# A change to a kernel

A Trainium2 kernel in raw Bass. Each change is traced through the code before it is run; then its result is given, and at the end why.

## The inputs

From the reference program:

~~~python
kernel_name = 'mk_lm_tower_d1_tok_ids1024_r4_6ead93'
~~~

The reference program's inputs, by name, type and shape:

~~~text
x: int32 [4, 1024]
L0_tok_emb_table: float32 [2000, 256]
L0_tok_Wq: float32 [4, 256, 64]
L0_tok_bq: float32 [4, 64]
L0_tok_Wk: float32 [4, 256, 64]
L0_tok_bk: float32 [4, 64]
L0_tok_Wv: float32 [4, 256, 64]
L0_tok_bv: float32 [4, 64]
L0_tok_Wf: float32 [256, 256]
L0_tok_bf: float32 [256]
L0_attn_Wq: float32 [256, 1024]
L0_attn_Wkv: float32 [256, 2048]
L0_attn_Wout: float32 [1024, 256]
L0_attn_b_out: float32 [256]
L0_attn_pos_emb: float32 [64, 64]
L0_ffn_router_w: float32 [8, 256]
L0_ffn_w1: float32 [8, 256, 1024]
L0_ffn_w2: float32 [8, 1024, 256]
~~~

## The kernel

This version passes the check below. Parts that the changes do not touch are left out, as marked.

~~~python
from contextlib import ExitStack
import concourse.bass as bass
from concourse import mybir
F32 = mybir.dt.float32
I32 = mybir.dt.int32
U32 = mybir.dt.uint32
ALU = mybir.AluOpType
ACT = mybir.ActivationFunctionType
AX = mybir.AxisListType.X
ds = bass.ds
P = 128
B, S, D = 4, 1024, 256
R = B * S
T = S // P
NT = R // P
KC = D // P
HB = 512
H1, DH = 4, 64
H2 = 16
NPAIR = B * H2 // 2
EPS = 1e-5
TMAX = DH
E, FF, TOPK = 8, 1024, 2
NR = R * TOPK
FC = FF // P
class Count:
    def __init__(self, eng, sem, base=0):
        self.eng, self.sem, self.base, self.n = eng, sem, base, 0
    def inc(self, instruction):
        self.n += 1
        instruction.then_inc(self.sem, 1)
    def link(self, instruction):
        self.inc(instruction)
        self.eng.wait_ge(self.sem, self.base + self.n)
def bcast(ap, shape):
    return ap.to_broadcast(shape)
# ... lines 37 to 49 left out
def token_stage(nc, keep, ids, emb, pos, wq, bq, wk, bk, wv, bv, wf, bf, b_out):
    with ExitStack() as ctx:
        def sb(name, shape, dt=F32):
            return ctx.enter_context(nc.sbuf_tensor(name, shape, dt))
        def sem(name):
            return ctx.enter_context(nc.semaphore(name))
# ... lines 56 to 73 left out
        work = [ctx.enter_context(nc.psum_tensor(f"work1_{i}", [P, HB], F32)) for i in range(2)]
        score = [ctx.enter_context(nc.psum_tensor(f"score1_{i}", [P, S], F32)) for i in range(2)]
        zp = ctx.enter_context(nc.psum_tensor("zp1", [P, S], F32))
# ... lines 77 to 91 left out
        n_act = sum(j[3] == "act" for j in jobs)
        n_dve = len(jobs) - n_act
        nb = len(work)
        def done_before(j, who):
            return sum(k[3] == who for k in jobs[:j])
        def first(name):
            return next(j for j, k in enumerate(jobs) if k[0] == name)
# ... lines 99 to 116 left out
        def _(pool):
            pool.wait_ge(s_ids, 16)
            for b in range(B):
                for t in range(b * T, (b + 1) * T):
                    pool.indirect_dma_start(rows[:, t, :], None, emb,
                                            bass.IndirectOffsetOnAxis(ap=ids_sb[:, t:t + 1], axis=0)).then_inc(s_gather, 16)
                pool.wait_ge(s_gather, 16 * (b + 1) * T)
                pool.sem_inc(s_batch, 1)
# ... lines 125 to 142 left out
                def head_max(h):
                    for t in range(T):
                        k = h * T + t
                        dve.wait_ge(s_score, b * H1 * T + k + 1)
                        nc.vector.reduce_max(mx[:, t:t + 1], score[k % 2][:, :], AX).then_inc(s_mx, 1)
                        dve.wait_ge(s_mx, b * H1 * T + k + 1)
                        nc.vector.tensor_scalar(nmx[:, h % 2, t:t + 1], mx[:, t:t + 1], -0.25, None, ALU.mult).then_inc(s_max, 1)
                def head_values(h):
                    dve.wait_ge(s_exp, b * H1 * T + (h + 1) * T)
                    dve_links.link(nc.vector.reciprocal(rsum[:, :], ssum[:, h % 2, :]))
                    nc.vector.tensor_tensor(
                        vs[:, h % 2, :, :], v[:, :, h * DH:(h + 1) * DH],
                        rsum[:, :].rearrange("p (t o) -> p t o", o=1).to_broadcast([P, T, DH]), ALU.mult).then_inc(s_vs, 1)
# ... lines 156 to 165 left out
                def norm(i, src, dst, done):
                    def root(last):
                        last.then_inc(s_var, 1)
                        dve.wait_ge(s_root, b * 3 + i + 1)
                    layernorm_rows(nc, dve_links.link, done, src, dst, T, stats, mv, rstd, root, lambda: nc.vector.tensor_copy(rstd[:, 0:1], stats[:, T - 1, 0:1]))
# ... lines 171 to 191 left out
                def empty(j, dst, func=ACT.Copy, **kw):
                    act.wait_ge(s_tr, b * n_act + done_before(j, "act") + 1)
                    nc.scalar.activation(dst, work[j % nb][:, :], func, **kw).then_inc(s_xT, 1)
# ... lines 195 to 218 left out
                def root(i):
                    act.wait_ge(s_var, b * 3 + i + 1)
                    nc.scalar.activation(rstd[:, :], mv[:, :, 1], ACT.Sqrt, bias=keep.eps[:, :]).then_inc(s_root, 1)
# ... lines 222 to 235 left out
                def bank(j):
                    k = j - nb
                    if k >= 0:
                        who = jobs[k][3]
                        pe.wait_ge(s_xT if who == "act" else s_v,
                                   b * (n_act if who == "act" else n_dve) + done_before(k, who) + 1)
                    return work[j % nb]
                def full(j, last):
                    last.then_inc(s_tr if jobs[j][3] == "act" else s_vp, 1)
                def transposes(j, src, c, h):
                    w = bank(j)
                    for i in range(4):
                        last = nc.tensor.transpose(w[:, i * P:(i + 1) * P],
                                                   src[:, 4 * h + i, c * P:(c + 1) * P], keep.ident[:, :])
                    full(j, last)
# ... lines 251 to 270 left out
                def scores(h, t):
                    k = h * T + t
                    if k >= 2:
                        pe.wait_ge(s_exp, b * H1 * T + k - 1)
                    for n in range(2):
                        last = nc.tensor.matmul(score[k % 2][:, n * HB:(n + 1) * HB], kT[:, h, t * P:(t + 1) * P],
                                                qT[:, h // 2, n * HB:(n + 1) * HB], start=True, stop=True)
                    last.then_inc(s_score, 1)
                def products(t):
                    for n in range(2):
                        for e in range(2):
                            last = nc.tensor.matmul(zp[e * DH:(e + 1) * DH, n * HB:(n + 1) * HB], vs[:, e, t, :],
                                                    probs[:, e, t, n * HB:(n + 1) * HB], start=(t == 0), stop=(t == T - 1))
                    last.then_inc(s_z, 1)
                def back(g):
                    pe.wait_ge(s_zc, b * 2 + g + 1)
                    for h in range(2):
                        j = first("back") + 2 * g + h
                        w = bank(j)
                        for i in range(4):
                            t = 4 * h + i
                            last = nc.tensor.transpose(w[:, i * P:(i + 1) * P], xT[:, g, t * P:(t + 1) * P], keep.ident[:, :])
                        full(j, last)
# ... lines 294 to 329 left out
PER, RISE = 5, 2
BLOCKS = (TMAX // RISE)
TAIL = BLOCKS * PER
BODY = S - TAIL
def hinge_blocks():
    out = []
    l = 1
    while True:
        a0 = next((a for a in range(BLOCKS) if 0.61 * PER * (a + 1) + 0.3 > RISE * a + l), BLOCKS)
        a1 = (TMAX - 1 - l) // RISE
        if a0 > a1:
            return out
        out.append((l, a0, a1 + 1))
        l += 1
HINGES = hinge_blocks()
N_RELU = 4
POOL = [n for n in range(1, 18) if n % 2]
N_POOL = len(POOL)
CHECK_AT = 2
GROUPS = T
RING = 4
NBANK = 6
SLOTS = 4
def cope_tables():
    import numpy as np
    low = RISE * (np.arange(TAIL) // PER)
    most = np.full(TAIL, 1e30, np.float32)
    for a in range(BLOCKS):
        covered = max((l for l, a0, a1 in HINGES if a0 <= a < a1), default=0)
        if RISE * a + covered < TMAX - 1:
            most[a * PER:(a + 1) * PER] = covered + 1
    return np.stack([(0.5 * (np.arange(TAIL) + 1) - low).astype(np.float32), most])
def cope_stage(nc, keep, a, saved):
    with ExitStack() as ctx:
        def sb(name, shape, dt=F32):
            return ctx.enter_context(nc.sbuf_tensor(name, shape, dt))
        def sem(name):
            return ctx.enter_context(nc.semaphore(name))
# ... lines 368 to 384 left out
        f = [sb(f"f{i}", [P, T, TAIL]) for i in range(2)]
        relu = [sb(f"relu{i}", [P, T * PER * max(a1 - a0 for l, a0, a1 in HINGES[i::N_RELU])]) for i in range(N_RELU)]
        pieces = sb("pieces", [P, T, TAIL])
        table = sb("table", [P, 2, TAIL])
# ... lines 389 to 392 left out
        slope, bend = sb("slope", [P, T, TMAX]), sb("bend", [P, T, TMAX])
# ... lines 394 to 397 left out
        bank = [ctx.enter_context(nc.psum_tensor(f"bank{i}", [P, HB], F32)) for i in range(NBANK)]
        pv = ctx.enter_context(nc.psum_tensor("pv", [P, S], F32))
# ... lines 400 to 406 left out
        s_part, s_padd, s_dadd = sem("hinge_for_pool"), sem("hinge_added_by_pool"), sem("hinge_added_by_dve")
# ... lines 408 to 412 left out
        def tail_jobs(s):
            return [("tail", s, i, "act") for i in range(3)] + [("ent", s, 0, "act")]
        def pair_jobs(s):
            return [[("pq", s, h, "act") for h in range(2)], [("pk", s, h, "act") for h in range(2)],
                    [("pv", s, h, "act") for h in range(2)], [("vtr", s, h, "act") for h in range(2)]]
        def body_jobs(m):
            first = [0, 2, 5, 8, 11, 14, 16, 16, 16]
            return range(first[m], first[m + 1])
# ... lines 421 to 443 left out
        def is_job(x):
            return x[0] != "PV"
        pro = [j for g in pro_plan for j in g]
        turn = [j for p in body_plan for g in p for j in g if is_job(j)]
        pad = -len(turn) % NBANK
        index = {}
        counts = {"act": 0, "dve": 0}
        last_of_bank = {}
        info = {}
        def place(part, jobs, first):
            n = {"act": 0, "dve": 0}
            pos = first
            for i, j in enumerate(jobs):
                n[j[3]] += 1
                info[(part, j)] = (pos % NBANK, n[j[3]], last_of_bank.get(pos % NBANK))
                last_of_bank[pos % NBANK] = (part, j)
                pos += 1
                if part == "turn" and i == len(jobs) // 2:
                    pos += pad
            return n
        n_pro = place("pro", pro, -len(pro))
        n_turn = place("turn", turn, 0)
        assert [j[3] for j in pro[-NBANK:]] == [j[3] for j in turn[-NBANK:]]
        class Place:
            def __init__(self, eng, part, it):
                self.eng, self.part, self.it = eng, part, it
            def at(self, who, n, part=None):
                part = part or self.part
                if part == "pro":
                    return n
                return n_pro[who] + self.it * n_turn[who] + n
            def job(self, j):
                return info[(self.part, j)]
            def head(self, sem, s, per, n):
                n += s * per + (per if sem in (s_pvm, s_es, s_copied, s_zero) else 0)
                assert n > 0
                self.eng.wait_ge(sem, n if self.part == "pro" else self.it * (SLOTS * per) + n)
        def pe_take(w, j):
            b, _, before = w.job(j)
            if before is None and w.part == "pro":
                return bank[b]
            part, prev = before
            who, n = prev[3], info[before][1]
            if part == w.part:
                w.eng.wait_ge(s_ra if who == "act" else s_rd, w.at(who, n))
            else:
                total = (n_pro if part == "pro" else n_turn)[who]
                w.eng.wait_ge(s_ra if who == "act" else s_rd, w.at(who, n - total))
            return bank[b]
        def pe_need(w, part, j):
            who, n = j[3], info[(part, j)][1]
            w.eng.wait_ge(s_ra if who == "act" else s_rd, w.at(who, n, part))
        def pe_job(w, j, b_of):
            kind, s, i, who = j
            ps = pe_take(w, j)
            if kind in ("pq", "pk", "pv"):
                x = ("pq", "pk", "pv").index(kind)
                for c in range(KC):
                    last = nc.tensor.matmul(ps[:, :], w_in[:, x, c, :], hT[:, c, ds(b_of * S + i * HB, HB)],
                                            start=(c == 0), stop=(c == KC - 1))
            elif kind == "vtr":
                pe_need(w, w.part, ("pv", s, 1, "act"))
                for n in range(4):
                    last = nc.tensor.transpose(ps[:, n * P:(n + 1) * P], vT[:, (4 * i + n) * P:(4 * i + n + 1) * P], ident[:, :])
            elif kind == "tail":
                for n, t in enumerate(range(3 * i, min(3 * i + 3, T))):
                    last = nc.tensor.matmul(ps[:, n * TAIL:(n + 1) * TAIL], q[s][:, t * P:(t + 1) * P], k[s][:, 0:TAIL],
                                            start=True, stop=True)
            elif kind == "ent":
                for t in range(T):
                    last = nc.tensor.matmul(ps[:, t * TMAX:(t + 1) * TMAX], q[s][:, t * P:(t + 1) * P], pos[:, :],
                                            start=True, stop=True)
            elif kind == "body":
                t, h = divmod(i, 2)
                last = nc.tensor.matmul(ps[:, 0:BODY // 2], q[s][:, t * P:(t + 1) * P],
                                        k[s][:, TAIL + h * (BODY // 2):TAIL + (h + 1) * (BODY // 2)], start=True, stop=True)
            elif kind == "row":
                for n in range(4):
                    last = nc.tensor.matmul(ps[DH:DH + 1, n * P:(n + 1) * P], shift[s % 2][:, 4 * i + n:4 * i + n + 1],
                                            ident[:, :], start=True, stop=True)
            elif kind == "tt":
                part, half = divmod(i, 2)
                c0, c1 = (0, P) if part == 0 else (P, TAIL)
                for n in range(4):
                    last = nc.tensor.transpose(ps[0:c1 - c0, n * P:(n + 1) * P], f[s % 2][:, 4 * half + n, c0:c1], ident[:, :])
            elif kind == "sT":
                m, h = divmod(i, 2)
                last = nc.tensor.matmul(ps[:, :], k[s][:, m * P:(m + 1) * P], q[s][:, h * HB:(h + 1) * HB], start=True, stop=True)
            elif kind == "sum":
                for t in range(T):
                    last = nc.tensor.matmul(ps[:, t:t + 1], esum[:, t * P:(t + 1) * P], one[:, :], start=True, stop=True)
            elif kind == "out":
                for n in range(2):
                    t = 2 * i + n
                    last = nc.tensor.matmul(ps[:, n * D:(n + 1) * D], prod[:, t * P:(t + 1) * P], wout[s][:, :], start=True, stop=True)
            last.then_inc(s_fa if who == "act" else s_fd, 1)
            return last
        block = ctx.enter_context(nc.Block())
        def pair_place(it, s):
            if s < 2:
                n = it * 2 + 1
            else:
                n = ((it + 1) % (NPAIR // 2)) * 2
            return n // (H2 // 2), n % (H2 // 2)
        @block.tensor
        def _(pe):
            pe.wait_ge(s_const, 16 * 3)
            pe.wait_ge(s_set, N_SET2)
            w = Place(pe, "pro", 0)
            for g in pro_plan:
                for j in g:
                    if j[0] == "pq" and j[2] == 0:
                        pe.wait_ge(s_w, 48)
                    if j[0] == "tail" and j[2] == 0:
                        pe_need(w, "pro", ("pk", 0, 1, "act"))
                    pe_job(w, j, 0)
            with pe.Fori(0, NPAIR // 2) as it:
                w = Place(pe, "turn", it)
                for s in range(SLOTS):
                    for gi, g in enumerate(body_plan[s]):
                        for j in g:
                            if j[0] == "PV":
                                p = j[2]
                                pe_need(w, "turn", ("sT", s, 4 * p + 3, "act") if p else ("tt", s, 3, "act"))
                                if p == 0:
                                    w.head(s_copied, s, 1, 0)
                                for h in range(2):
                                    for e in range(2):
                                        last = nc.tensor.matmul(pv[e * DH:(e + 1) * DH, h * HB:(h + 1) * HB], v[s][:, 2 * p + e, :],
                                                                ex[(2 * p + e) % RING][:, h * HB:(h + 1) * HB],
                                                                start=(p == 0), stop=(p == T // 2 - 1))
                                last.then_inc(s_pvm, 1)
                                continue
                            if j[0] == "row" and j[2] == 0:
                                w.head(s_m, s, 1, 1)
                            if j[0] == "tt" and j[2] == 0:
                                w.head(s_xt, s, 1, 1)
                            if j[0] == "sT" and j[2] == 2:
                                pe_need(w, "turn", ("row", s, 1, "act"))
                            if j[0] == "pq" and j[2] == 0:
                                pe.wait_ge(s_w, it * (2 * 48) + 48 * (2 + s // 2))
                            if j[0] == "tail" and j[2] == 0:
                                if s % 2 == 0:
                                    pe_need(w, "turn", ("pk", (s + 2) % SLOTS, 1, "act"))
                                w.head(s_zero, s, 1, 0)
                            if j[0] == "out" and j[2] == 0:
                                pe.wait_ge(s_wo, it * (2 * 64) + 64 * (1 + s // 2))
                            if j[0] == "sum":
                                w.head(s_es, s, T - 1, T - 1)
                                w.head(s_copied, s, 1, 1)
                            b_of = pe.snap(pair_place(it, s)[0]) if j[0] in ("pq", "pk", "pv") else 0
                            pe_job(w, j, b_of)
        def act_read(w, j):
            b, n, _ = w.job(j)
            w.eng.wait_ge(s_fa, w.at("act", n))
            return bank[b]
        def act_job(w, j):
            kind, s, i, _ = j
            ps = act_read(w, j)
            half = slice(i % 2 * HB, (i % 2 + 1) * HB)
            if kind in ("pq", "pk"):
                dst, scale = (q, 1.0) if kind == "pq" else (k, DH ** -0.5)
                for e in range(2):
                    last = nc.scalar.activation(dst[s + e][0:DH, half], ps[e * DH:(e + 1) * DH, :], ACT.Copy, scale=scale)
            elif kind == "pv":
                last = nc.scalar.activation(vT[:, half], ps[:, :], ACT.Copy)
            elif kind == "vtr":
                for e in range(2):
                    last = nc.scalar.activation(v[s + e][:, 4 * i:4 * i + 4, :],
                                                ps[:, :].rearrange("p (n d) -> p n d", n=4)[:, :, e * DH:(e + 1) * DH], ACT.Copy)
            elif kind == "tail":
                t0, t1 = 3 * i, min(3 * i + 3, T)
                src = ps[:, 0:(t1 - t0) * TAIL].rearrange("p (t c) -> p t c", t=t1 - t0)
                nc.scalar.activation(gate[:, t0:t1, :], src, ACT.Tanh, scale=0.5)
                last = nc.scalar.activation(f[s % 2][:, t0:t1, :], src, ACT.Copy)
            elif kind == "ent":
                last = nc.scalar.activation(ent[s % 2][:, :, :], ps[:, :].rearrange("p (t c) -> p t c", t=T), ACT.Copy)
            elif kind == "row":
                last = nc.scalar.activation(q[s][DH:DH + 1, half], ps[DH:DH + 1, :], ACT.Copy)
            elif kind == "tt":
                if i < 2:
                    last = nc.scalar.activation(ex[0][:, half], ps[:, :], ACT.Copy)
                else:
                    last = nc.scalar.activation(ex[1][0:TAIL - P, half], ps[0:TAIL - P, :], ACT.Copy)
            elif kind == "sT":
                m = i // 2
                last = nc.scalar.activation(ex[m % RING][:, half], ps[:, :], ACT.Exp)
            last.then_inc(s_ra, 1)
        def groups_of_hinges(m):
            cuts = [0, 0, 3, 6, 9, 13, 18, len(HINGES), len(HINGES)]
            return range(cuts[m], cuts[m + 1])
        N_PART = N_POOL + 1
        OWN = [n for n in range(1, len(HINGES)) if n not in POOL]
        N_DVE = len(OWN)
        def buffer_free(w, s, n):
            p, before = n - N_RELU, 0
            if p < 0:
                if w.part == "pro":
                    return
                before = 1
                p = max(x for x in range(len(HINGES)) if x % N_RELU == n % N_RELU)
            if p == 0:
                w.head(s_part, s - before, N_PART, 1)
            elif p in POOL:
                w.head(s_padd, s - before, N_POOL, POOL.index(p) + 1)
            else:
                w.head(s_dadd, s - before, N_DVE, OWN.index(p) + 1)
        def act_hinges(w, s, m):
            for n in groups_of_hinges(m):
                l, a0, a1 = HINGES[n]
                if n == 0:
                    w.head(s_p, s, 1, 1)
                buffer_free(w, s, n)
                cols = (a1 - a0) * PER
                nc.scalar.activation(relu[n % N_RELU][:, 0:T * cols].rearrange("p (t c) -> p t c", t=T),
                                     above[:, :, a0 * PER:a1 * PER], ACT.Relu, bias=keep.minus[:, l:l + 1]).then_inc(s_relu, 1)
        def act_check(w, s):
            w.head(s_over, s, 1, 1)
            w.head(s_gate, s, 1, 1)
            nc.scalar.activation(gate[:, :, :], above[:, :, :], ACT.Relu, scale=-1.0, accum_out=breach[:, s % 2, 0:1]).then_inc(s_seen, 1)
            w.head(s_seen, s, 3, 1)
            nc.scalar.activation(gate[:, :, :], over[:, :, :], ACT.Relu, accum_out=breach[:, s % 2, 1:2]).then_inc(s_seen, 1)
            w.head(s_seen, s, 3, 2)
            nc.scalar.activation(gate[:, :, 0], above[:, :, TAIL - 1], ACT.Relu, scale=-1.0, bias=lack[:, :],
                                 accum_out=breach[:, s % 2, 2:3]).then_inc(s_seen, 1)
        def ring_free(w, s, m):
            w.head(s_pvm, s, T // 2, (m - RING) // 2 + 1)
            w.head(s_es, s, T - 1, max(m - RING, 1) if m >= RING else m + 1 - RING)
        def tail_exp(w, s):
            w.head(s_m, s, 1, 1)
            for t in range(T):
                last = nc.scalar.activation(f[s % 2][:, t, :], f[s % 2][:, t, :], ACT.Exp, bias=nmax[s % 2][:, t:t + 1])
            last.then_inc(s_xt, 1)
        @block.scalar
        def _(act):
            act.wait_ge(s_set, N_SET2)
            w = Place(act, "pro", 0)
            for gi, g in enumerate(pro_plan):
                for j in g:
                    if j[3] == "act":
                        if j[0] == "tail" and j[1] == 1 and j[2] == 0:
                            act.wait_ge(s_gate, 1)
                            act.wait_ge(s_seen, 3)
                        act_job(w, j)
                if gi:
                    act_hinges(w, 0, gi - 1)
                if gi - 1 == CHECK_AT:
                    act_check(w, 0)
            tail_exp(w, 0)
            with act.Fori(0, NPAIR // 2) as it:
                w = Place(act, "turn", it)
                for s in range(SLOTS):
                    for gi, g in enumerate(body_plan[s]):
                        for j in g:
                            if j[0] == "PV" or j[3] != "act":
                                continue
                            if j[2] % 2 == 0 and (j[0] == "sT" or j[0] == "tt"):
                                ring_free(w, s, j[2] // 2)
                            if j[0] == "tail" and j[2] == 0:
                                act_hinges(w, s + 1, GROUPS - 2)
                            if j[0] == "tail" and j[2] == 0:
                                w.head(s_gate, s, 1, 2)
                                w.head(s_seen, s, 3, 6)
                            if j[0] == "tt" and j[2] == 2:
                                w.eng.wait_ge(s_ra, w.at("act", w.job(("sT", s, 3, "act"))[1]))
                            act_job(w, j)
                            if j[0] == "tail" and j[2] == 2:
                                w.head(s_pvm, s, T // 2, T // 2)
                                n = info[("turn", ("out", (s - 1) % SLOTS, 3, "dve"))][1]
                                act.wait_ge(s_rd, w.at("dve", n if s else n - n_turn["dve"]))
                                nc.scalar.activation(prod[:, :], pv[:, :], ACT.Copy).then_inc(s_copied, 1)
                        if gi != GROUPS - 2:
                            act_hinges(w, s + 1, gi)
                        if gi == CHECK_AT:
                            act_check(w, s + 1)
                    tail_exp(w, s + 1)
        def low_of(tab, a0, a1, l):
            first = RISE * a0 + l
            return tab[:, :, first:RISE * (a1 - 1) + l + 1:RISE].rearrange("p t (a o) -> p t a o", o=1)\
                .to_broadcast([P, T, a1 - a0, PER])
        def blocks(ap, a0, a1):
            return ap[:, :, a0 * PER:a1 * PER].rearrange("p t (a r) -> p t a r", r=PER)
        def dve_first(w, s, part, link):
            e = s % 2
            if part == 0:
                w.eng.wait_ge(s_ra, after_copy(w, s, ("tail", s % SLOTS, 2, "act")))
                if s:
                    w.head(s_seen, s, 3, 0)
                    w.head(s_over, s, 1, 0)
                link(nc.vector.tensor_tensor_scan(above[:, :, :].rearrange("p t c -> p (t c)"),
                                                  carry[:, :, :].rearrange("p t c -> p (t c)"),
                                                  gate[:, :, :].rearrange("p t c -> p (t c)"), 0.0, ALU.mult, ALU.add))
                nc.vector.scalar_tensor_tensor(above[:, :, :], above[:, :, :], 0.5,
                                               table[:, 0:1, :].to_broadcast([P, T, TAIL]), ALU.mult, ALU.add).then_inc(s_p, 1)
            else:
                w.head(s_p, s, 1, 1)
                w.head(s_prep, s, 3, 3)
                link(nc.vector.tensor_tensor(blocks(gate, 0, BLOCKS), blocks(above, 0, BLOCKS), low_of(slope, 0, BLOCKS, 0), ALU.mult))
                nc.vector.tensor_tensor(f[e][:, :, :], f[e][:, :, :], gate[:, :, :], ALU.add).then_inc(s_gate, 1)
                w.head(s_gate, s, 1, 1)
        N_FIRST = 2
        def after_copy(w, s, j):
            if w.part == "pro":
                return w.at("act", info[("pro", j)][1])
            return w.at("act", info[("turn", j)][1] - (n_turn["act"] if s == 1 else 0))
        def dve_hinges(w, s, m, link):
            for n in groups_of_hinges(m):
                l, a0, a1 = HINGES[n]
                cols = (a1 - a0) * PER
                w.head(s_relu, s, len(HINGES), n + 1)
                line = relu[n % N_RELU][:, 0:T * cols]
                by_block = line.rearrange("p (t a r) -> p t a r", t=T, r=PER)
                if n not in OWN:
                    nc.vector.tensor_tensor(by_block if n else blocks(pieces, a0, a1), by_block,
                                            low_of(bend, a0, a1, l), ALU.mult).then_inc(s_part, 1)
                else:
                    link(nc.vector.tensor_tensor(by_block, by_block, low_of(bend, a0, a1, l), ALU.mult))
                    nc.vector.tensor_tensor(f[s % 2][:, :, a0 * PER:a1 * PER], f[s % 2][:, :, a0 * PER:a1 * PER],
                                            line.rearrange("p (t c) -> p t c", t=T), ALU.add).then_inc(s_dadd, 1)
                    w.head(s_dadd, s, N_DVE, OWN.index(n) + 1)
        def dve_full(w, j):
            b, n, _ = w.job(j)
            w.eng.wait_ge(s_fd, w.at("dve", n))
            return bank[b]
        def dve_job(w, j, rows_at=None):
            kind, s, i, _ = j
            ps = dve_full(w, j)
            if kind == "body":
                t, h = divmod(i, 2)
                last = nc.vector.reduce_max(bmax[:, t, h:h + 1], ps[:, 0:BODY // 2], AX)
            elif kind == "sum":
                last = nc.vector.reciprocal(rcol[:, :], ps[:, 0:T])
            elif kind == "out":
                for n in range(2):
                    row = rows[:, ds(rows_at[n], 1), :].rearrange("p o d -> p (o d)")
                    last = nc.vector.scalar_tensor_tensor(row, ps[:, n * D:(n + 1) * D], rcol[:, 2 * i + n:2 * i + n + 1], row,
                                                          ALU.mult, ALU.add)
            last.then_inc(s_rd, 1)
        def dve_last(w, s, link):
            e = s % 2
            w.head(s_padd, s, N_POOL, N_POOL)
            link(nc.vector.tensor_tensor(f[e][:, :, :], f[e][:, :, :], pieces[:, :, :], ALU.add))
            w.head(s_seen, s, 3, 3)
            nc.vector.tensor_tensor(found[:, :], found[:, :], breach[:, e, :], ALU.add)
            link(nc.vector.tensor_reduce(tmax[:, :], f[e][:, :, :], AX, ALU.max))
            w.eng.wait_ge(s_rd, w.at("dve", w.job(("body", s % SLOTS, 2 * T - 1, "dve"))[1]))
            link(nc.vector.tensor_tensor(bm[:, :], bmax[:, :, 0], bmax[:, :, 1], ALU.max))
            link(nc.vector.tensor_tensor(bm[:, :], bm[:, :], ent[e][:, :, TMAX - 1], ALU.add))
            link(nc.vector.tensor_tensor(bm[:, :], bm[:, :], tmax[:, :], ALU.max))
            link(nc.vector.tensor_scalar(nmax[e][:, :], bm[:, :], -1.0, None, ALU.mult))
            nc.vector.tensor_tensor(shift[e][:, :], ent[e][:, :, TMAX - 1], bm[:, :], ALU.subtract).then_inc(s_m, 1)
        N_LAST = 6
        per_head = N_FIRST + N_DVE + N_LAST
        @block.vector
        def _(dve):
            for s in range(SLOTS):
                nc.vector.memset(q[s][DH:P, :], 0.0).then_inc(s_set, 1)
                nc.vector.memset(k[s][DH:P, :], 0.0).then_inc(s_ones, 1)
            for ap, val in ((one[:, :], 1.0), (zero[:, :], 0.0), (slope[:, :, TMAX - 1:TMAX], 0.0),
                            (found[:, :], 0.0), (pos[DH:P, :], 0.0),
                            (lack[:, :], float(TMAX - 1 - RISE * (BLOCKS - 1)))):
                nc.vector.memset(ap, val).then_inc(s_set, 1)
            nc.vector.memset(carry[:, :, :], 1.0).then_inc(s_ones, 1)
            dve.wait_ge(s_ones, SLOTS + 1)
            for s in range(SLOTS):
                nc.vector.memset(k[s][DH:DH + 1, :], 1.0).then_inc(s_set, 1)
            nc.vector.memset(carry[:, :, 0:1], 0.0).then_inc(s_set, 1)
            dve.wait_ge(s_const, 16 * 3)
            dve.wait_ge(s_set, N_SET2)
            w = Place(dve, "pro", 0)
            chain = Count(dve, s_c)
            for gi, g in enumerate(pro_plan):
                if gi:
                    for j in g:
                        if j[3] == "dve":
                            dve_job(w, j)
                    if gi <= 2:
                        dve_first(w, 0, gi - 1, chain.link)
                    dve_hinges(w, 0, gi - 1, chain.link)
            dve_last(w, 0, chain.link)
            dve_first(w, 1, 0, chain.link)
            assert chain.n == per_head + 1
            with dve.Fori(0, NPAIR // 2) as it:
                w = Place(dve, "turn", it)
                for s in range(SLOTS):
                    chain = Count(dve, s_c, it * (SLOTS * per_head) + (s + 1) * per_head + 1)
                    for gi, g in enumerate(body_plan[s]):
                        for j in g:
                            if j[0] == "body":
                                dve_job(w, j)
                        if gi == 0:
                            dve_first(w, s + 1, 1, chain.link)
                        dve_hinges(w, s + 1, gi, chain.link)
                        if gi == GROUPS - 2:
                            dve_last(w, s + 1, chain.link)
                    dve_first(w, s + 2, 0, chain.link)
                    if s == 0:
                        dve.wait_ge(s_saved, 16)
                    for j in body_plan[s][-1]:
                        if j[0] == "sum":
                            dve_job(w, j)
                            w.eng.wait_ge(s_rd, w.at("dve", w.job(j)[1]))
                        elif j[0] == "out":
                            dve_job(w, j, [dve.snap(((it * 2 + s // 2) // (H2 // 2)) * T + 2 * j[2] + n) for n in range(2)])
            nc.vector.tensor_reduce(keep.excess[:, :], found[:, :], AX, ALU.max).then_inc(s_rev, 1)
            dve.wait_ge(s_rev, 1)
        @block.gpsimd
        def _(pool):
            def prepare(w, s):
                e = s % 2
                w.eng.wait_ge(s_ra, after_copy(w, s, ("ent", s % SLOTS, 0, "act")))
                if w.part == "turn":
                    w.head(s_dadd, s, N_DVE, 0)
                nc.gpsimd.tensor_tensor(slope[:, :, 0:TMAX - 1], ent[e][:, :, 1:TMAX], ent[e][:, :, 0:TMAX - 1],
                                        ALU.subtract).then_inc(s_prep, 1)
                w.head(s_prep, s, 3, 1)
                nc.gpsimd.tensor_tensor(bend[:, :, 1:TMAX], slope[:, :, 1:TMAX], slope[:, :, 0:TMAX - 1],
                                        ALU.subtract).then_inc(s_prep, 1)
                w.head(s_prep, s, 3, 2)
                nc.gpsimd.tensor_tensor(blocks(f[e], 0, BLOCKS), blocks(f[e], 0, BLOCKS), low_of(ent[e], 0, BLOCKS, 0),
                                        ALU.add).then_inc(s_prep, 1)
            def pool_hinges(w, s):
                w.head(s_p, s, 1, 1)
                if w.part == "turn":
                    w.head(s_seen, s, 3, 0)
                nc.gpsimd.tensor_tensor(over[:, :, :], above[:, :, :], table[:, 1:2, :].to_broadcast([P, T, TAIL]),
                                        ALU.subtract).then_inc(s_over, 1)
                for m in range(GROUPS):
                    for n in groups_of_hinges(m):
                        if n not in POOL:
                            continue
                        l, a0, a1 = HINGES[n]
                        i = POOL.index(n)
                        w.head(s_part, s, N_PART, i + 2)
                        if i:
                            w.head(s_padd, s, N_POOL, i)
                        cols = slice(a0 * PER, a1 * PER)
                        nc.gpsimd.tensor_tensor(pieces[:, :, cols], pieces[:, :, cols],
                                                relu[n % N_RELU][:, 0:T * (a1 - a0) * PER].rearrange("p (t c) -> p t c", t=T),
                                                ALU.add).then_inc(s_padd, 1)
                    if m and w.part == "turn":
                        add_exp(w, s - 1, m)
            def add_exp(w, s, m):
                w.eng.wait_ge(s_ra, w.at("act", info[("turn", ("tt", s, 3, "act") if m == 1 else ("sT", s, 2 * m + 1, "act"))][1]))
                if m == 1:
                    n = info[("turn", ("sum", (s - 1) % SLOTS, 0, "dve"))][1]
                    w.eng.wait_ge(s_rd, w.at("dve", n if s else n - n_turn["dve"]))
                    nc.gpsimd.tensor_tensor(esum[:, :], ex[0][:, :], ex[1][:, :], ALU.add).then_inc(s_es, 1)
                else:
                    w.head(s_es, s, T - 1, m - 1)
                    nc.gpsimd.tensor_tensor(esum[:, :], esum[:, :], ex[m % RING][:, :], ALU.add).then_inc(s_es, 1)
            pool.wait_ge(s_set, N_SET2)
            pool.wait_ge(s_const, 16 * 3)
            pool.sem_inc(s_zero, 1)
            pool.sem_inc(s_copied, 1)
            pool.sem_inc(s_pvm, T // 2)
            pool.sem_inc(s_es, T - 1)
            prepare(Place(pool, "pro", 0), 0)
            pool_hinges(Place(pool, "pro", 0), 0)
            with pool.Fori(0, NPAIR // 2) as it:
                w = Place(pool, "turn", it)
                for s in range(SLOTS):
                    prepare(w, s + 1)
                    pool_hinges(w, s + 1)
                    pool.wait_ge(s_ra, w.at("act", info[("turn", ("sT", s, 2 * T - 1, "act"))][1]))
                    w.head(s_es, s, T - 1, T - 1)
                    z = zero[DH:DH + 1, 0:1].to_broadcast([1, S])
                    nc.gpsimd.tensor_tensor(q[s][DH:DH + 1, :], z, z, ALU.add).then_inc(s_zero, 1)
                    w.head(s_zero, s, 1, 1)
        def weights_used(s):
            if s == 2:
                return info[("turn", ("pv", 2, 1, "act"))][1]
            return info[("pro", ("pv", 0, 1, "act"))][1] - n_pro["act"]
        @block.sync
        def _(sp):
            sp.dma_start(saved.rearrange("(t p) d -> p t d", p=P), rows[:, :, :]).then_inc(s_saved, 16)
            sp.dma_start(pos[0:DH, :], a["L0_attn_pos_emb"]).then_inc(s_const, 16)
            sp.dma_start(table[:, :, :].rearrange("p a c -> p (a c)"), a["tables"].rearrange("a c -> (a c)").partition_broadcast(P)).then_inc(s_const, 16)
            sp.dma_start(keep.minus[:, :], a["minus"].partition_broadcast(P)).then_inc(s_const, 16)
            wq_r = a["L0_attn_Wq"].rearrange("(c p) n -> p c n", p=P)
            wkv_r = a["L0_attn_Wkv"].rearrange("(c p) n -> p c n", p=P)
            def pair_weights(col):
                for x, src, c in ((0, wq_r, col), (1, wkv_r, col), (2, wkv_r, col + H2 * DH)):
                    sp.dma_start(w_in[:, x, :, :], src[:, :, ds(c, P)]).then_inc(s_w, 16)
            def out_weights(even, odd, s):
                for e, at in enumerate((even, odd)):
                    for half in (slice(0, DH), slice(DH, P)):
                        sp.dma_start(wout[s + e][half, :], a["L0_attn_Wout"][ds(at, DH), :]).then_inc(s_wo, 16)
            pair_weights(0)
            out_weights(0, DH, 0)
            with sp.Fori(0, NPAIR // 2) as it:
                w = Place(sp, "turn", it)
                for s in (0, 2):
                    _, hp = pair_place(it, s)
                    col, odd = sp.snap(hp * P), sp.snap(hp * P + DH)
                    sp.wait_ge(s_ra, w.at("act", weights_used(s)))
                    pair_weights(col)
                    sp.wait_ge(s_ra, w.at("act", info[("turn", ("row", s, 1, "act"))][1]))
                    out_weights(col, odd, (s + 2) % SLOTS)
            sp.wait_ge(s_saved, 16)
            sp.wait_ge(s_wo, 64 * (NPAIR + 1))
            sp.wait_ge(s_w, 48 * (NPAIR + 1))
N_SET2 = 2 * SLOTS + 6 + 1
def verdict_stage(nc, keep):
    with ExitStack() as ctx:
        line = ctx.enter_context(nc.psum_tensor("line", [1, P], F32))
        low = ctx.enter_context(nc.sbuf_tensor("lowest", [1, 2], F32))
        s_line, s_low, s_is, s_flag = (ctx.enter_context(nc.semaphore(x)) for x in
                                       ("breach_in_line", "lowest_found", "breach_judged", "flag_set"))
        block = ctx.enter_context(nc.Block())
        @block.tensor
        def _(pe):
            nc.tensor.matmul(line[:, :], keep.excess[:, :], keep.ident[:, :], start=True, stop=True).then_inc(s_line, 1)
        @block.vector
        def _(dve):
            dve.wait_ge(s_line, 1)
            nc.vector.tensor_reduce(low[:, 0:1], line[:, :], AX, ALU.max).then_inc(s_low, 1)
            dve.wait_ge(s_low, 1)
            nc.vector.tensor_scalar(low[:, 1:2], low[:, 0:1], 0.0, None, ALU.is_gt).then_inc(s_is, 1)
            dve.wait_ge(s_is, 1)
            nc.vector.tensor_copy(keep.flag[:, :], low[:, 1:2]).then_inc(s_flag, 1)
            dve.wait_ge(s_flag, 1)
def general_cope_stage(nc, keep, a, saved):
    with ExitStack() as ctx:
        def sb(name, shape, dt=F32):
            return ctx.enter_context(nc.sbuf_tensor(name, shape, dt))
        def sem(name):
            return ctx.enter_context(nc.semaphore(name))
        rows, hT, ident = keep.rows, keep.hT, keep.ident
        w_in, wout = sb("gw_in", [P, 3, KC, P]), sb("gwout", [P, D])
        pos, number = sb("gpos", [DH, TMAX]), sb("gnumber", [P, TMAX])
        q, k = [sb(f"gq{e}", [DH, S]) for e in range(2)], [sb(f"gk{e}", [DH, S]) for e in range(2)]
        vT, v = sb("gvT", [P, S]), sb("gv", [P, T, P])
        qt, ent, slope = sb("gqt", [DH, P]), sb("gent", [P, TMAX]), sb("gslope", [P, TMAX])
        gate, p, f, part, ones = (sb(n, [P, S]) for n in ("ggate", "gp", "gf", "gpart", "gones"))
        prob, probT = sb("gprob", [P, S]), sb("gprobT", [P, T, P])
        top, ntop, total, recip = (sb(n, [P, 1]) for n in ("gtop", "gntop", "gtotal", "grecip"))
        o, oT = sb("go", [P, P]), sb("goT", [P, P])
        bank = [ctx.enter_context(nc.psum_tensor(f"gbank{i}", [P, HB], F32)) for i in range(8)]
        s_const, s_w, s_set = sem("g_consts_in"), sem("g_weights_in"), sem("g_set")
        s_pj, s_pjc, s_vt, s_vc = sem("g_projected"), sem("g_qkv_copied"), sem("g_v_turned"), sem("g_v_copied")
        s_qt, s_sc, s_cp, s_f, s_c = sem("g_q_tile"), sem("g_scores"), sem("g_scores_copied"), sem("g_max"), sem("g_dve_chain")
        s_ex, s_nr, s_tp, s_tc = sem("g_exp"), sem("g_normalised"), sem("g_probs_turned"), sem("g_probsT_copied")
        s_o, s_oc, s_at, s_ac = sem("g_product"), sem("g_product_copied"), sem("g_product_turned"), sem("g_productT_copied")
        s_y, s_add = sem("g_out"), sem("g_added")
        block = ctx.enter_context(nc.Block())
        PB = H2 // 2
        CHAIN = 5 + 3 * (TMAX - 1) + 3
        @block.sync
        def _(sp):
            flag = sp.value_load(keep.flag[0:1, 0:1], min_val=0, max_val=1)
            with sp.If(flag == 1):
                sp.dma_start(pos[:, :], a["L0_attn_pos_emb"]).then_inc(s_const, 16)
                sp.dma_start(number[:, :], a["number"].partition_broadcast(P)).then_inc(s_const, 16)
                sp.dma_start(rows[:, :, :], saved.rearrange("(t p) d -> p t d", p=P)).then_inc(s_const, 16)
                wq_r = a["L0_attn_Wq"].rearrange("(c p) n -> p c n", p=P)
                wkv_r = a["L0_attn_Wkv"].rearrange("(c p) n -> p c n", p=P)
                with sp.Fori(0, B) as b:
                    with sp.Fori(0, PB) as hp:
                        col = sp.snap(hp * P)
                        colv = sp.snap(hp * P + H2 * DH)
                        sp.wait_ge(s_add, (b * PB + hp) * T)
                        sp.dma_start(w_in[:, 0, :, :], wq_r[:, :, ds(col, P)]).then_inc(s_w, 16)
# ... lines 1007 to 1139 left out
def route_stage(nc, keep, a, xp):
    with ExitStack() as ctx:
        def sb(name, shape, dt=F32):
            return ctx.enter_context(nc.sbuf_tensor(name, shape, dt))
        def sem(name):
            return ctx.enter_context(nc.semaphore(name))
# ... lines 1146 to 1158 left out
        before, total = sb("before", [P, NT, E]), sb("total", [P, NT, E])
# ... lines 1160 to 1165 left out
        work = [ctx.enter_context(nc.psum_tensor(f"work3_{i}", [P, HB], F32)) for i in range(4)]
        plog = ctx.enter_context(nc.psum_tensor("plog", [P, HB], F32))
        pcount = [ctx.enter_context(nc.psum_tensor(f"pcount{i}", [P, HB], F32)) for i in range(2)]
# ... lines 1169 to 1174 left out
        def _(sp):
            with nc.allow_non_contiguous_dma(reason="the router's weights, transposed: 8 KB"):
                for c in range(KC):
                    sp.dma_start(rw[:, c, :], a["L0_ffn_router_w"][:, c * P:(c + 1) * P].rearrange("e p -> p e")).then_inc(s_in, 16)
# ... lines 1179 to 1201 left out
                def root(last):
                    last.then_inc(s_var, 1)
                    dve.wait_ge(s_root, b + 1)
# ... lines 1205 to 1248 left out
        def _(act):
            with act.Fori(0, B) as b:
                act.wait_ge(s_var, b + 1)
                nc.scalar.activation(rstd[:, :], mv[:, :, 1], ACT.Sqrt, bias=keep.eps[:, :]).then_inc(s_root, 1)
                for i in range(4):
                    c, h = divmod(i, 2)
                    act.wait_ge(s_tr, b * 4 + i + 1)
                    nc.scalar.activation(nT[:, c, h * HB:(h + 1) * HB], work[i][:, :], ACT.Copy).then_inc(s_nT, 1)
                act.wait_ge(s_e, b + 1)
                nc.scalar.activation(ratio[:, :], diff[:, :], ACT.Exp).then_inc(s_ed, 1)
# ... lines 1259 to 1282 left out
def expert_stage(nc, keep, a, xp, yp):
    with ExitStack() as ctx:
        def sb(name, shape, dt=F32):
            return ctx.enter_context(nc.sbuf_tensor(name, shape, dt))
        def sem(name):
            return ctx.enter_context(nc.semaphore(name))
        CR = NR // E
        CT = CR // P
# ... lines 1291 to 1296 left out
        pt = [ctx.enter_context(nc.psum_tensor(f"pt{i}", [P, HB], F32)) for i in range(2)]
        ph = [ctx.enter_context(nc.psum_tensor(f"ph{i}", [P, HB], F32)) for i in range(3)]
        py = [ctx.enter_context(nc.psum_tensor(f"py{i}", [P, HB], F32)) for i in range(3)]
# ... lines 1300 to 1302 left out
        NH, NY = FC * CR // HB, CT // 2
# ... lines 1304 to 1308 left out
            def load(e, i):
                at = slice(e, e + 1) if isinstance(e, int) else ds(e, 1)
                sp.dma_start(x[i][:, :, :], xv[at].rearrange("o p t d -> p (o t) d")).then_inc(s_in[i], 16)
                sp.dma_start(w1[i][:, :, :], a["L0_ffn_w1"][at].rearrange("o (c p) f -> p (o c) f", p=P)).then_inc(s_in[i], 16)
                sp.dma_start(w2[i][:, :, :], a["L0_ffn_w2"][at].rearrange("o (c p) f -> p (o c) f", p=P)).then_inc(s_in[i], 16)
# ... lines 1314 to 1321 left out
        def _(pool):
            with pool.Fori(0, E // 2) as it:
                for i in range(2):
                    e = pool.snap(it * 2 + i)
                    pool.wait_ge(s_ys, it * (2 * NY) + (i + 1) * NY)
                    pool.dma_start(yv[ds(e, 1)].rearrange("o p t d -> p (o t) d"), y[i][:, :, :]).then_inc(s_out, 16)
            pool.wait_ge(s_out, 16 * E)
# ... lines 1329 to 1358 left out
        def _(act):
            with act.Fori(0, E // 2) as it:
                for i in range(2):
                    nh, ny = it * (2 * NH) + i * NH, it * (2 * NY) + i * NY
                    act.wait_ge(s_y, ny)
                    for j in range(NH):
                        f, h = divmod(j, CR // HB)
                        act.wait_ge(s_h, nh + j + 1)
                        nc.scalar.activation(hT[:, f, h * HB:(h + 1) * HB], ph[j % 3][:, :], ACT.Gelu).then_inc(s_g, 1)
        @block.vector
        def _(dve):
            with dve.Fori(0, E // 2) as it:
                for i in range(2):
                    nx, ny = it * 8 + i * 4, it * (2 * NY) + i * NY
                    for j in range(4):
                        c, h = divmod(j, 2)
                        dve.wait_ge(s_tr, nx + j + 1)
                        nc.vector.tensor_copy(xT[:, c, h * HB:(h + 1) * HB], pt[j % 2][:, :]).then_inc(s_xT, 1)
                    dve.wait_ge(s_out, it * 32 + max(i - 1, 0) * 16)
                    for j in range(NY):
                        dve.wait_ge(s_y, ny + j + 1)
                        nc.vector.tensor_copy(y[i][:, 2 * j:2 * j + 2, :], py[j % 3][:, :].rearrange("p (k d) -> p k d", k=2)).then_inc(s_ys, 1)
def combine_stage(nc, keep, yp, out):
    with ExitStack() as ctx:
        RG = 6
        got = [ctx.enter_context(nc.sbuf_tensor(f"got{i}", [P, TOPK, D], F32)) for i in range(RG)]
        s_got = [ctx.enter_context(nc.semaphore(f"gathered{i}")) for i in range(RG)]
        s_sum, s_first, s_out = (ctx.enter_context(nc.semaphore(x)) for x in ("summed", "first_added", "out_written"))
        block = ctx.enter_context(nc.Block())
        @block.gpsimd
        def _(pool):
            for t in range(NT):
                if t >= RG:
                    pool.wait_ge(s_sum, t - RG + 1)
                for i in range(TOPK):
                    pool.indirect_dma_start(got[t % RG][:, i, :], None, yp,
                                            bass.IndirectOffsetOnAxis(ap=keep.place[:, i, t:t + 1], axis=0)).then_inc(s_got[t % RG], 16)
        @block.vector
        def _(dve):
            for t in range(NT):
                dve.wait_ge(s_got[t % RG], 32 * (t // RG + 1))
                row = keep.rows[:, t, :]
                nc.vector.scalar_tensor_tensor(row, got[t % RG][:, 0, :], keep.weight[:, 0, t:t + 1], row, ALU.mult, ALU.add).then_inc(s_first, 1)
                dve.wait_ge(s_first, t + 1)
                nc.vector.scalar_tensor_tensor(row, got[t % RG][:, 1, :], keep.weight[:, 1, t:t + 1], row, ALU.mult, ALU.add).then_inc(s_sum, 1)
        @block.sync
        def _(sp):
            for t in range(0, NT, 4):
                sp.wait_ge(s_sum, t + 4)
                sp.dma_start(out[t * P:(t + 4) * P, :].rearrange("(t p) d -> p t d", p=P), keep.rows[:, t:t + 4, :]).then_inc(s_out, 16)
            sp.wait_ge(s_out, 16 * (NT // 4))
class Keep:
    pass
def program(nc, a, out, dbg=None):
    with ExitStack() as ctx:
        def sb(name, shape, dt=F32):
            return ctx.enter_context(nc.sbuf_tensor(name, shape, dt))
# ... lines 1416 to 1422 left out
        with nc.sbuf_tensor("hT", [P, KC, R], F32) as keep.hT:
# ... lines 1424 to 1427 left out
            saved = nc.dram_tensor("saved_rows", [R, D], F32, kind="Internal").ap()
# ... lines 1429 to 1432 left out
            if dbg:
                with nc.semaphore("dbgs") as s, nc.Block() as block:
                    @block.sync
                    def _(sp):
                        sp.dma_start(dbg["acc"].rearrange("(t p) d -> p t d", p=P), keep.rows[:, :, :]).then_inc(s, 16)
                        sp.dma_start(dbg["ex"], keep.excess[:, :]).then_inc(s, 16)
                        sp.dma_start(dbg["hT"], keep.hT[:, :, :]).then_inc(s, 16)
                        sp.wait_ge(s, 48)
        keep.place = sb("place", [P, TOPK, NT], I32)
        keep.weight = sb("weight", [P, TOPK, NT])
        xp = nc.dram_tensor("sorted_rows", [NR, D], F32, kind="Internal").ap()
        yp = nc.dram_tensor("sorted_results", [NR, D], F32, kind="Internal").ap()
# ... lines 1445 to 1447 left out
FORCE = 0
def constants(nc, keep):
    with nc.semaphore("zeros_set") as s_zero, nc.semaphore("const_set") as s_set, nc.Block() as block:
        @block.gpsimd
        def _(pool):
            nc.gpsimd.memset(keep.ident[:, :], 0.0).then_inc(s_zero, 1)
            nc.gpsimd.memset(keep.eps[:, :], EPS).then_inc(s_zero, 1)
            pool.wait_ge(s_zero, 2)
            nc.gpsimd.affine_select(out=keep.ident[:, :], in_=keep.ident[:, :], compare_op=ALU.not_equal, fill=1.0,
                                    base=0, pattern=[[-1, P]], channel_multiplier=1).then_inc(s_set, 1)
            pool.wait_ge(s_set, 1)
DEBUG = False
def kernel(**inputs):
# ... lines 1461 to 1478 left out
    for name, v in arrays.items():
        feed[f"in_{name}"] = v
        aps[name] = nc.dram_tensor(f"in_{name}", v.shape, I32 if v.dtype.kind == "i" else F32, kind="ExternalInput").ap()
    out = nc.dram_tensor("out_rows", [R, D], F32, kind="ExternalOutput").ap()
    dbg = None
    if DEBUG:
        dbg = {"rows": nc.dram_tensor("dbg_rows", [R, D], F32, kind="ExternalOutput").ap(),
               "hT": nc.dram_tensor("dbg_hT", [P, KC, R], F32, kind="ExternalOutput").ap(),
               "ex": nc.dram_tensor("dbg_ex", [P, 1], F32, kind="ExternalOutput").ap(),
               "acc": nc.dram_tensor("dbg_acc", [R, D], F32, kind="ExternalOutput").ap()}
# ... lines 1489 to 1492 left out
~~~

## The check

Each version is built for the chip and then run in the instruction-level simulator with its race detector on. The run must end, and the outputs must be finite and agree with the reference within bounds. A version can fail by a data race, a semaphore race, a deadlock, NaN or inf, wrong values, a read of memory that it has not written, or a refusal by the build. The simulator fills memory that was never written with NaN and refuses most reads of bytes that still belong to an earlier tile. The race detector takes semaphore waits and drains, with what follows from them, as order. Queue order serves between TensorE's matmuls and transposes, except in the row-tile case below; on another engine it does not order a compute instruction's write after an earlier compute instruction's read, whatever the distance. It also counts as data races, when nothing orders them, two engines on one PSUM bank and 32-partition quadrant, reads included; two matmuls from different row tiles of one tiling mode into one bank and quadrant; and two Pool instructions in which different Q7 cores both read or both write the same 16 partitions, the cores being counted from each operand's start partition. A wait on an engine's compute instruction covers its earlier compute instructions. Most reads of SBUF or PSUM bytes last written under another tensor's name are refused, padding included.

## Change 1, to the kernel above

~~~diff
--- before.py
+++ after.py
@@ -630,7 +630,7 @@
                 last = nc.scalar.activation(ex[m % RING][:, half], ps[:, :], ACT.Exp)
             last.then_inc(s_ra, 1)
         def groups_of_hinges(m):
-            cuts = [0, 0, 3, 6, 9, 13, 18, len(HINGES), len(HINGES)]
+            cuts = [0, 3, 5, 8, 11, 15, 19, len(HINGES), len(HINGES)]
             return range(cuts[m], cuts[m + 1])
         N_PART = N_POOL + 1
         OWN = [n for n in range(1, len(HINGES)) if n not in POOL]
@@ -817,8 +817,9 @@
                     for j in g:
                         if j[3] == "dve":
                             dve_job(w, j)
-                    if gi <= 2:
-                        dve_first(w, 0, gi - 1, chain.link)
+                    if gi == 1:
+                        dve_first(w, 0, 0, chain.link)
+                        dve_first(w, 0, 1, chain.link)
                     dve_hinges(w, 0, gi - 1, chain.link)
             dve_last(w, 0, chain.link)
             dve_first(w, 1, 0, chain.link)
~~~

### Trace

1. Hunk 1 alters `cuts` in `groups_of_hinges`. This moves hinges between groups 0..6 for ACT (`act_hinges`), DVE (`dve_hinges`) and Pool (`pool_hinges`). It touches `relu`, `pieces`, `f`, `bend`, `s_relu`, `s_part`, `s_padd` and `s_dadd`. Hunk 2 moves `dve_first(w, 0, 1, ...)` in the DVE prologue from gi 2 to gi 1, which touches `gate`, `f[0]`, `slope`, `s_prep` and `s_gate`.

2. Is each hinge still issued once and in order? For `HINGES`, a0 is the first a with 1.05a + 3.35 > l, and a1 = (63-l)//2. At l=23, a0=19 and a1=20. At l=24, a0=20 and a1=19, so the list ends with 23 hinges, n=0..22. The new groups are 0-2, 3-4, 5-7, 8-10, 11-14, 15-18, 19-22 and empty. The sequence 0..22 is intact, so the counts n+1, `POOL.index(n)+1` and `OWN.index(n)+1` keep their meaning. N_DVE is 22-9=13, unchanged.

3. Group 0 was empty and now holds 0, 1, 2. Is `bend` ready when DVE reads it there? In the turn, gi 0 runs `dve_first(w, s + 1, 1, ...)` before `dve_hinges(w, s + 1, gi, ...)`, and it waits `w.head(s_prep, s, 3, 3)`. In the prologue, hinges of group 0 run at gi 1. Without hunk 2 they would precede that wait; with it, part 1 comes first. Closed by the `s_prep` wait.

4. Prologue part 1 directly after part 0: it reads `above` after `w.head(s_p, s, 1, 1)`, meaning s_p>=1. It overwrites `gate`, which the scan read; `link` waited for that scan. `f[0]` was copied by the tails, covered by the `s_ra` wait, then added to by Pool's third prepare instruction, covered by s_prep>=3. The closing `w.head(s_gate, s, 1, 1)` precedes hinge 2's add to `f[0]`. The chain still counts two links, so the assert on `chain.n` holds.

5. Can DVE at prologue gi 1 hang on `s_prep`? Prepare waits the `ent` copy of head 0. `pro_plan` is left out, so its group is not printed; `tail_jobs` puts `ent` straight after the three tails, and part 0 already waits for tail 2 at gi 1. DVE drains the bodies of its group before the wait. ACT's hinges 0-2 need only s_p, since `buffer_free` returns for n<4 in "pro". Hinge 4, which needs s_part>=1, comes after ACT's gi 2 jobs. No printed line forms a cycle.

6. Relu buffers in the turn: at gi 0, ACT writes buffers 0, 1, 2 for head s+1. The previous users are n=20, 21, 22, all in OWN, so `w.head(s_dadd, s - before, ...)` waits 10+1, 11+1 and 12+1 of head s. DVE posted these in its group 6 one slot earlier, after the final read. For s+1=1 in the first iteration this refers to prologue head 0. Hinge 0 also waits s_p, which `dve_first(w, s + 2, 0, ...)` posts before the `sum` and `out` jobs, so ACT does not wait on those jobs.

7. Is there a cycle through Pool? Its order is hinges(m), then `add_exp(m)`, which waits exp sT 2m+1 (`tt` 3 for m=1).
   - Middle: hinge 13 (group 4) needs hinge 9 (group 3), behind `add_exp(2)`; formerly hinge 11 in group 4 needed 7 in group 3, the same reach.
   - Hinge 17 (group 5) needs 13 in group 4, behind `add_exp(3)`; formerly 13 sat in group 5, behind `add_exp(4)`. Easier.
   - Hinge 21 needs 17 in group 5, as before. Hinge 22 needs 18, now DVE group 5 instead of 6.

   In the other direction, `ring_free` for sT of groups 5 to 7 needs `add_exp(m-4)`, behind Pool hinges of that group. Groups 1..6 had ACT-dependent hinges ahead of their adds: 1 and 3 in the first two, and so on; only the number within a group differs. Group 0 has no add.

8. `pieces`: DVE's hinge 0 overwrites it at gi 0. Its last reader is `dve_last` of the previous head, through `link`, so that read has completed. Pool's n=1 waits s_part 2, covering hinges 0 and 1, and each later Pool add waits `s_padd` i. Hinge 0 spans all 32 blocks, so nothing is unwritten.

9. `slope` and `bend` overwritten by Pool: `prepare` waits `w.head(s_dadd, s, N_DVE, 0)`, all 13 OWN adds of the old head. The last is n=22, and a wait on it covers DVE's earlier reads.

10. `above` and `gate`: the next scan comes after DVE saw all 23 `s_relu` and the `s_seen`/`s_over` waits. `act_check` at gi 2 waits `s_gate` before writing `gate`. In the prologue that gate now arrives sooner, so its wait is only met earlier.

11. Values: additions to `f` and to `pieces` keep their order, so the numbers do not move. No shape or operand changes.

12. No fault was found. The riskiest new access is DVE's use of `bend` and `f[0]` in prologue group 0, closed by the `s_prep` wait and the `s_gate` wait in part 1. The remaining doubt is a cycle through the unprinted plans, which the group-by-group comparison makes unlikely. The forecast is a pass.

Verdict before the run: it passes the check (chance of passing: 88 in 100).

### Result

The version passed the check.

## Why change 1 passed

A near version failed with a data race:

~~~text
RaceCondition: Single-core race (core 0)
READ(bend) without proper synchronization with prior op WRITE(bend) which is Pool instruction #43, but this READ is only synchronized with Pool instructions through #40.
Prior Instruction I-5481 :  PL TensorTensor wait:S[entries_prepared]>=1 out=[dt.float32@bend_set+1:[[512, 128], [64, 8], [1, 63]]] in=[dt.float32@slope_set+1:[[512, 128], [64, 8], [1, 63]], dt.float32@slope_set:[[512, 128], [64, 8], [1, 63]]] op=AluOpType.subtract  update:S[entries_prepared]++1
[cut]
~~~

From that version to this one:

~~~diff
--- before.py
+++ after.py
@@ -818,6 +818,7 @@
                         if j[3] == "dve":
                             dve_job(w, j)
-                    if gi <= 2:
-                        dve_first(w, 0, gi - 1, chain.link)
+                    if gi == 1:
+                        dve_first(w, 0, 0, chain.link)
+                        dve_first(w, 0, 1, chain.link)
                     dve_hinges(w, 0, gi - 1, chain.link)
             dve_last(w, 0, chain.link)
~~~

The weakest place is the DVE prologue at gi 1. With `cuts` at `[0, 3, 5, ...]`, group 0 holds hinges 0, 1 and 2, so `dve_hinges(w, 0, gi - 1, chain.link)` reads `bend` already at gi 1. Pool writes `bend` in `prepare`. The first DVE wait in the prologue that covers that write is `w.head(s_prep, s, 3, 3)`, in part 1 of `dve_first`. This version issues `dve_first(w, 0, 1, chain.link)` at gi 1, ahead of the hinges, so DVE waits for 3 on `s_prep` first.

The near version kept `if gi <= 2:` and so ran part 1 only at gi 2, after group 0. The message names the unordered write: the Pool subtract into `bend`, waiting `S[entries_prepared]>=1`, which is the second instruction of `prepare`. It is Pool #43, while the read was ordered only through #40. The reader is not named; it is likely hinge 0's `low_of(bend, a0, a1, l)`. Hinge 2's add to `f[0]` would also have come before part 1 (not run separately).

The rule comes from the check and the message: DVE needs a semaphore wait that covers Pool's write. In the old `cuts`, `[0, 0, 3, ...]` left group 0 empty, so part 1 at gi 2 preceded every hinge. In the loop, part 1 already stands before the hinges at gi 0.

On a chip. No chip run of this version is shown, and a pass in the simulator leaves that open.

The trace in hindsight. Step 3 decided it: it predicted that without hunk 2 the group 0 hinges "would precede that wait", which is the near version's race. Step 4 covered the moved part itself. The recount agrees: 23 hinges, 9 in `POOL`, 13 in `OWN`, and waits of 11, 12 and 13 for buffers 0 to 2.

Step 7 is false in "Groups 1..6 had ACT-dependent hinges ahead of their adds": the old group 6 was 18-22 and the new one is 19-22, and `POOL` ends at 17, so of groups 1 to 6 only 1 to 5 held Pool hinges. This does not affect the result.

Steps 5 and 7 rested on the left-out plans. The run settles their doubt about a cycle for this schedule in the simulator.

To carry over. When work moves into an earlier, formerly empty group of a software pipeline, check in the prologue as well as in the loop that the wait covering its operands is issued on that engine before the first moved read.
